# A change to a kernel

A Trainium2 kernel in raw Bass. Each change is traced through the code before it is run; then its result is given, and at the end why.

## The inputs

From the reference program:

~~~python
kernel_name = 'mk_gps_d1_gnn_r8_19b7ab'
~~~

The reference program's inputs, by name, type and shape:

~~~text
x: float32 [2500, 256]
src: int32 [42500]
dst: int32 [42500]
edge_attr_18: float32 [42500, 18]
edge_attr_256: float32 [42500, 256]
edge_attr_54: float32 [42500, 54]
L0_gnn_w_f1a: float32 [54, 64]
L0_gnn_w_f1b: float32 [64, 256]
L0_gnn_w_f2a: float32 [18, 64]
L0_gnn_w_f2b: float32 [64, 256]
L0_gnn_c1_wl: float32 [256, 256]
L0_gnn_c1_bl: float32 [256]
L0_gnn_c1_wr: float32 [256, 256]
L0_gnn_c2_wl: float32 [256, 256]
L0_gnn_c2_bl: float32 [256]
L0_gnn_c2_wr: float32 [256, 256]
L0_gnn_lin1_w: float32 [256, 256]
L0_gnn_lin1_b: float32 [256]
L0_gnn_lin2_w: float32 [256, 256]
L0_gnn_lin2_b: float32 [256]
L0_gnn_cat_w: float32 [512, 256]
L0_gnn_cat_b: float32 [256]
L0_gnn_gn_w: float32 [256]
L0_gnn_gn_b: float32 [256]
L0_gnn_gn_ms: float32 [256]
L0_mix_wq: float32 [256, 256]
L0_mix_bq: float32 [256]
L0_mix_wk: float32 [256, 256]
L0_mix_bk: float32 [256]
L0_mix_wv: float32 [256, 256]
L0_mix_bv: float32 [256]
L0_mix_wo: float32 [256, 256]
L0_mix_bo: float32 [256]
L0_ffn_W_gat: float32 [256, 16]
L0_ffn_att_src: float32 [4, 4]
L0_ffn_att_dst: float32 [4, 4]
L0_ffn_b_gat: float32 [16]
L0_ffn_ln_gamma: float32 [16]
L0_ffn_ln_beta: float32 [16]
L0_ffn_W1: float32 [4, 256, 512]
L0_ffn_b1: float32 [4, 512]
L0_ffn_W2: float32 [4, 512, 256]
L0_ffn_b2: float32 [4, 256]
L0_ffn_edge_index: int32 [2, 131072]
~~~

## The kernel

This version passes the check below. Parts that the changes do not touch are left out, as marked.

~~~python
from contextlib import ExitStack
import numpy as np
import concourse.bass as bass
from concourse import mybir
ALU = mybir.AluOpType
ACT = mybir.ActivationFunctionType
F32 = mybir.dt.float32
BF16 = mybir.dt.bfloat16
I32 = mybir.dt.int32
F22 = mybir.dt.float32r
AX = mybir.AxisListType.X
RMAX = bass.bass_isa.ReduceOp.max
P = 128
N = 2500
C = 256
NB = 125
T = N // NB
NW = 500
NC = N // NW
# ... lines 20 to 25 left out
NWIN = NCH
# ... lines 27 to 31 left out
MIXER = 8 * NC
E2 = 131072
EC = E2 // P
HEADS, NEXP = 4, 4
HE = HEADS * NEXP
# ... lines 37 to 50 stand in the diff
HID = 512
HM = HID // P
HALF = NW // 2
MAGIC = 12582912.0
EPS = 1e-5
class Steps:
    def __init__(self, eng, sem):
        self.eng, self.sem, self.base, self.k = eng, sem, 0, 0
    def did(self, ins):
        ins.then_inc(self.sem, 1)
        self.k += 1
    def settle(self):
        self.eng.wait_ge(self.sem, self.base + self.k)
    def then(self, ins):
        self.did(ins)
        self.settle()
    def restart(self, base):
        self.base, self.k = base, 0
def build(nc, x, src, dst, ea54, ea256, edges, wf1aT, wf1b, wlrT, lin, catw, vecs,
          wkv, bkv, wq, wo, wgat, atts, attd, bgat, lng, lnb,
          w1, b1, w2, b2, out):
    with ExitStack() as ctx:
        def sb(name, shape, dt=F32):
            return ctx.enter_context(nc.sbuf_tensor(name, shape, dt))
        def sem(name):
            return ctx.enter_context(nc.semaphore(name))
        psum = ctx.enter_context(nc.psum_tensor("psum", [P, 8, 512], F32))
        bank = [psum[:, i, :] for i in range(8)]
# ... lines 79 to 84 stand in the diff
        xT = sb("xT", [P, 2, N])
        ident = sb("ident", [P, P])
        iota = sb("iota", [P, DW])
        hmask = sb("hmask", [P, P])
        both = sb("both_windows", [P, WIN])
# ... lines 90 to 101 left out
        b1c = sb("b1c", [P, NEXP * HM])
        fbias = sb("fbias", [P, 4])
        key_total = sb("key_total", [P, 2])
        srt = sb("srt", [P, 8])
        small = sb("small", [P, 2 * NWIN])
        ared = sb("ared", [P, 2 * NWIN])
        cellf = sb("cellf", [P, 8])
        celli = sb("celli", [P, 8], I32)
# ... lines 110 to 113 left out
        second_feature = sb("second_feature", [P, NW])
        digit_pairs = sb("digit_pairs", [P, RB, 2], BF16)
        cnt_upper = sb("cnt_upper", [P, CCOLS], BF16)
        cnt_lower = sb("cnt_lower", [P, CCOLS], BF16)
        srci = sb("srci", [P, IDX, CT], I32)
# ... lines 119 to 124 stand in the diff
        feat = [fraw[:, FT * P * i:FT * P * i + FT * P].rearrange("p (t e) -> p t e", t=FT) for i in range(2)]
        parts = sb("parts", [P, 2 * CH], F22)
        wf = sb("filter_weights", [P, C])
        TU = 2 * DH * TS + DW
        values = [parts[:, TU * i:TU * i + 2 * DH * TS].rearrange("p (k d v) -> p k d v", k=2, d=DH) for i in range(2)]
        digit = [parts[:, TU * i + 2 * DH * TS:TU * i + TU] for i in range(2)]
# ... lines 131 to 172 left out
        Y = cut(low, 0, T, NEXP, C)
# ... lines 174 to 198 left out
        tab = cut(high, o, T, 24); o += T * 24
        td = cut(high, o, T, TD); o += T * TD
# ... lines 201 to 212 left out
        own_exp = cut(high, o, T, HEADS); o += T * HEADS
        last_exp = cut(high, o, T, HEADS); o += T * HEADS
        last = cut(high, o, 24); o += 24
# ... lines 216 to 218 left out
        logit_ends = cut(high, o, 16); o += 16
        logit_ends_all = cut(high, o, 16); o += 16
# ... lines 221 to 260 left out
        waits_passed = sem("waits_passed")
# ... lines 262 to 292 left out
        reduced_over_partitions = sem("reduced_over_partitions")
# ... lines 294 to 321 left out
        sum_rows_ready = sem("sum_rows_ready")
        expert_weights_loaded = [sem(f"expert_weights_loaded{i}") for i in range(2)]
        gat_vectors_loaded = sem("gat_vectors_loaded")
        gat_weights_ready = sem("gat_weights_ready")
# ... lines 326 to 331 stand in the diff
        slow_vector_steps = sem("slow_vector_steps")
        slow_sources_ready = sem("slow_sources_ready")
        slow_sources_gathered = sem("slow_sources_gathered")
        slow_maxima_by_partition = sem("slow_maxima_by_partition")
# ... lines 336 to 338 left out
        last_source_loaded = sem("last_source_loaded")
# ... lines 340 to 349 left out
        hidden_ready = sem("hidden_ready")
        expert_multiplied = sem("expert_multiplied")
# ... lines 352 to 359 left out
        last_arguments = sem("last_arguments")
        last_functions = sem("last_functions")
# ... lines 362 to 368 left out
        def over(v, *shape):
            return v.unsqueeze(len(shape) - 1).broadcast_to(shape)
        @block.sync
        def _(sp):
# ... lines 373 to 396 left out
            npass = sp.value_load(celli[0:1, 0:1], min_val=1, max_val=N // WIN + 1)
            with sp.Fori(0, npass) as p:
                with sp.Fori(0, NCH // IDX) as i:
                    for j in range(IDX):
# ... lines 401 to 403 left out
                        ft = ea54[bass.ds(c, 1)].rearrange("o f t p -> (o f) t p")
# ... lines 405 to 410 left out
                        sp.dma_start(srci[:, a, :], src[bass.ds(c + AHEAD, 1)].rearrange("o p t -> (o p) t")
                                     ).then_inc(indices_loaded[a], 16)
                        sp.dma_start(gate[j % DEPTH], ea256[bass.ds(c, 1)].rearrange("o p (t c) -> (o p) t c", t=CT)
                                     ).then_inc(gate_loaded[j % DEPTH], 16)
            sp.wait_ge(messages_summed, npass * (2 * NCH) + 2 * DEPTH)
            sp.dma_start(esrc, edges[0].rearrange("(p c) -> p c", p=P)).then_inc(second_edges_loaded, 16)
            sp.dma_start(edst, edges[1].rearrange("(p c) -> p c", p=P)).then_inc(second_edges_loaded, 16)
            for e in range(2):
                if e == 1:
# ... lines 420 to 425 stand in the diff
            sp.dma_start(attb[:, HE:2 * HE], attd.partition_broadcast(P)).then_inc(gat_vectors_loaded, 16)
            for i, v in enumerate((bgat, lng, lnb)):
                sp.dma_start(bgb[:, HE * i:HE * i + HE], v.partition_broadcast(P)).then_inc(gat_vectors_loaded, 16)
            sp.dma_start(b2b, b2.rearrange("e c -> (e c)").partition_broadcast(P)).then_inc(gat_vectors_loaded, 16)
            sp.wait_ge(tables_ready, 1)
            for b in ROWS:
                sp.dma_start(source_rows_d.rearrange("(t p) c -> p t c", p=NB)[b], tab[b, :, 0:TS]).then_inc(tables_stored, 16)
            sp.wait_ge(span_compared, 1)
            wide = sp.value_load(celli[0:1, 3:4], min_val=0, max_val=1)
            with sp.If(wide):
# ... lines 436 to 438 left out
                sp.dma_start(segment_maxima_d.rearrange("n h -> (n h)").unsqueeze(0), max_reduced[0:1, :]).then_inc(slow_maxima_stored, 16)
                sp.wait_ge(slow_maxima_stored, 16)
                sp.dma_start(segment_max[0:NB], segment_maxima_d.rearrange("(t p) h -> p t h", p=NB)).then_inc(slow_maxima_loaded, 16)
            sp.wait_ge(tables_ready, 2)
            for b in ROWS:
                sp.dma_start(dest_rows_d.rearrange("(t p) c -> p t c", p=NB)[b], td[b]).then_inc(tables_stored, 16)
            sp.wait_ge(tables_stored, 64)
            sp.dma_start(last[:, 0:TS], source_rows_d[N - 1, :].partition_broadcast(P)).then_inc(last_source_loaded, 16)
            for e in range(2, NEXP):
                sp.wait_ge(expert_multiplied, 2 + 2 * NC * (e - 1))
# ... lines 449 to 453 left out
            sp.dma_start(node_counts[0:NB], counts_d.rearrange("a b -> (a b)").rearrange("(t p) -> p t", p=NB),
                         allow_slow_non_contiguous=True).then_inc(counts_loaded, 16)
# ... lines 456 to 461 left out
        def _(pool):
# ... lines 463 to 471 left out
            pool.partition_all_reduce(ared[:, :], small[:, :], P, RMAX).then_inc(reduced_over_partitions, 1)
            pool.wait_ge(rows_stored, 32 * NC)
            pool.wait_ge(window_bases_ready, 1)
            npass = pool.value_load(celli[0:1, 0:1], min_val=1, max_val=N // WIN + 1)
            with pool.Fori(0, npass) as p:
                with pool.Fori(0, NCH // IDX) as i:
                    for j in range(IDX):
                        pool.wait_ge(indices_loaded[j], (p * (NCH // IDX) + i) * 16 + 16)
                        for h, tiles in enumerate((range(0, 4), range(4, CT))):
                            pool.wait_ge(messages_summed, p * (2 * NCH) + i * (2 * IDX) + (2 * j + h + 1))
                            pool.sem_inc(waits_passed, 1)
                            for t in tiles:
                                pool.indirect_dma_start(
                                    gath[j % DEPTH][:, t, :], None, xn_rows_d,
                                    bass.IndirectOffsetOnAxis(ap=srci[:, j, t:t + 1], axis=0)
                                ).then_inc(sources_gathered[j % DEPTH][h], 16)
# ... lines 488 to 494 stand in the diff
                pool.wait_ge(tables_stored, 32)
                with pool.Fori(0, EC) as c:
                    pool.wait_ge(slow_sources_ready, c + 1)
                    pool.sem_inc(waits_passed, 1)
                    pool.indirect_dma_start(srow, None, source_rows_d,
                                            bass.IndirectOffsetOnAxis(ap=sidx, axis=0)).then_inc(slow_sources_gathered, 16)
# ... lines 501 to 506 stand in the diff
                pool.sem_inc(waits_passed, 1)
                for t in range(G):
                    pool.indirect_dma_start(sources[b][:, t, :], None, source_rows_d,
                                            bass.IndirectOffsetOnAxis(ap=index[b][:, 0, t:t + 1], axis=0)).then_inc(round_gathered[b], 16)
                    pool.indirect_dma_start(dests[b][:, t, :], None, dest_rows_d,
                                            bass.IndirectOffsetOnAxis(ap=index[b][:, 1, t:t + 1], axis=0)).then_inc(round_gathered[b], 16)
            for r in range(ROUNDS):
                gathers(r, r % 2)
            with pool.Fori(0, rem) as r:
                gathers(r + ROUNDS, ROUNDS % 2)
            with pool.Fori(0, NC) as n:
                for h in range(2):
                    pool.wait_ge(last_expert_taken, n * 2 + (h + 1))
                    v = Y[0:NB, bass.ds(n * BW + 2 * h, 2), NEXP - 1, :]
                    pool.tensor_tensor(v, v, b2b[0:NB, C * (NEXP - 1):].unsqueeze(1).broadcast_to((NB, 2, C)),
                                       ALU.add).then_inc(last_expert_biased, 1)
        @block.tensor
        def _(pe):
# ... lines 525 to 661 left out
            with pe.Fori(0, NC) as n:
# ... lines 663 to 668 left out
                pe.sem_inc(waits_passed, 1)
# ... lines 670 to 711 left out
            pe.matmul(bank[6][0:DH * TS, 0:DW], zeros[:, 0:DH * TS], zeros, start=True, stop=True,
# ... lines 713 to 715 left out
            def tile_sums(r, i):
                pe.wait_ge(outer_ready, r * G + (i + 1))
                for k in range(2):
                    ins = pe.matmul(bank[6][0:DH * TS, 0:DW], values[i % 2][:, k].rearrange("p d v -> p (d v)"),
                                    digit[i % 2], start=False, stop=True, skip_group_check=True)
                ins.then_inc(outer_summed, 1)
            def quarter(r, k):
                pe.wait_ge(counts_ready, r * 4 + (k + 1))
                for t in range(QT):
                    ins = pe.matmul(bank[7][0:RB, 0:RB], upper_hot[k % 2][:, t // 2, :, t % 2],
                                    lower_hot[k % 2][:, t // 2, :, t % 2],
                                    start=False, stop=True, skip_group_check=True)
                ins.then_inc(counts_summed, 1)
                tile_sums(r, 2 * k)
                tile_sums(r, 2 * k + 1)
            def hidden(e, n, r, h):
                for mm in range(HM):
                    pe.wait_ge(hidden_ready, r * 8 + (h * 4 + mm + 1))
                    for k in range(2):
                        ins = pe.matmul(bank[mm][:, 0:HALF],
                                        W1s[e % 2][:, k, P * mm:P * mm + P],
                                        xT[:, k, bass.ds(n * NW + h * HALF, HALF)],
                                        start=(k == 0), stop=(k == 1))
                    ins.then_inc(hidden_multiplied, 1)
            def results(e, r, h):
                pe.wait_ge(hidden_ready, r * 8 + (h * 4 + 8))
                for b in range(2):
                    for k in range(HM):
                        ins = pe.matmul(bank[4 + h][0:NB, C * b:C * b + C], hid[h][:, k, NB * b:NB * b + NB],
                                        W2s[e % 2][:, k, :], start=(k == 0), stop=(k == HM - 1))
                ins.then_inc(expert_multiplied, 1)
            def step(e, n, with_round=True):
                r = n + e * NC
# ... lines 749 to 773 stand in the diff
                    tile_sums(i + ROUNDS, t)
            pe.wait_ge(value_sums_copied, 1)
            for b in range(BW):
                ins = pe.transpose(bank[7][0:NB, DH * TS * b:DH * TS * b + DH * TS],
                                   vsum[0:DH * TS, NB * b:NB * b + NB], ident[0:DH * TS, 0:DH * TS])
# ... lines 779 to 788 stand in the diff
            act.sem_inc(filters_multiplied, 4)
            act.sem_inc(messages_summed, 2 * DEPTH)
            act.sem_inc(window_copied, 2)
            act.sem_inc(window_added, 2)
            act.sem_inc(window_transposed, 2)
            act.sem_inc(outer_summed, 2)
            act.sem_inc(counts_summed, 2)
            act.sem_inc(expert_taken, 2)
            act.sem_inc(expert_multiplied, 2)
            act.sem_inc(hidden_ready, 4)
            act.sem_inc(dense_biased, 4)
            act.sem_inc(cat_taken, 2)
            act.sem_inc(cat_multiplied, 2)
            act.sem_inc(windows_moved, 1)
            act.sem_inc(attention_normalised, 2)
            act.sem_inc(mix_taken, 2)
            act.sem_inc(normaliser_taken, 2)
# ... lines 806 to 822 left out
            for t in range(T):
                act.wait_ge(kv_taken, t + 1)
                act.activation(kexp[0:NB, t % KV, :], kraw[0:NB, t % KV, :], ACT.Exp)
# ... lines 826 to 835 left out
            def mixer(p, i):
# ... lines 837 to 841 left out
                if k < 2:
                    act.activation(q_feature[k], bank[7][:, 0:NW], ACT.Exp, bias=col(CBQ, k))
# ... lines 844 to 852 left out
            npass = act.value_load(celli[0:1, 0:1], min_val=1, max_val=N // WIN + 1)
            def select(p, c, j):
                q = p * NCH + c
                act.wait_ge(messages_summed, q * 2 + 4)
                for t in range(CT):
                    ins = act.activation(sel[j][:, t, :], iota[:, 0:WIN], ACT.Abs,
                                         bias=nrel[:, bass.ds(c, 1), t:t + 1].rearrange("p o t -> p (o t)"))
# ... lines 860 to 870 left out
            with act.Fori(0, npass) as p:
# ... lines 872 to 887 left out
            with act.Fori(0, NC) as n:
# ... lines 889 to 893 left out
                for mm in range(2):
                    act.wait_ge(cat_multiplied, n * 2 + (mm + 3))
                    act.activation(HT[:, mm, bass.ds(n * NW, NW)], bank[4 + mm][:, 0:NW], ACT.Identity,
# ... lines 897 to 911 left out
            def exponents(r):
                act.wait_ge(logits_ready, r + 1)
                act.activation(weighted[:, :, HE:TS], edge_logit, ACT.Exp).then_inc(exponents_ready, 1)
            def gelus(e, r, h):
                act.wait_ge(expert_multiplied, r * 2 + (h + 1))
                for mm in range(HM):
# ... lines 918 to 943 stand in the diff
                    exponents(r + ROUNDS)
            act.wait_ge(outer_summed, rem * G + (G * ROUNDS + 2))
            act.copy(vsum[0:DH * TS, :], bank[6][0:DH * TS, 0:DW]).then_inc(value_sums_copied, 1)
            last_gelus(1)
            act.wait_ge(last_arguments, 2)
            act.activation(sd[0:NB, :], scores[0:NB, :, 0], ACT.Sqrt, bias=epsc[0:NB, :]).then_inc(last_functions, 1)
            last_results(1)
            last_gelus(2)
            act.wait_ge(last_arguments, 3)
            act.activation(gates[0:NB], gates[0:NB], ACT.Exp).then_inc(last_functions, 1)
# ... lines 954 to 958 left out
        def _(dve):
            st = Steps(dve, vector_steps)
            TT, TS1, STT = dve.tensor_tensor, dve.tensor_scalar, dve.scalar_tensor_tensor
# ... lines 962 to 966 left out
            st.settle()
# ... lines 968 to 971 left out
            def measure_windows():
                dve.wait_ge(destinations_loaded, 16)
                st.then(dve.tensor_copy(nrel[:, :, :], nrel[:, :, :].bitcast(I32)))
                st.did(dve.tensor_reduce(small[:, 0:NWIN], nrel_w, AX, ALU.min))
                dve.tensor_reduce(small[:, NWIN:2 * NWIN], nrel_w, AX, ALU.max)
                st.settle()
                dve.tensor_scalar(small[:, 0:NWIN], small[:, 0:NWIN], -1.0, None, ALU.mult).then_inc(windows_measured, 1)
            def measure(rows, g):
                for t in range(BW * g, BW * g + BW):
                    st.did(dve.bn_stats(stats[0:NB, t, :], rows[0:NB, t, :]))
                st.settle()
# ... lines 983 to 985 left out
            def normalise(rows, out_rows, k, g):
# ... lines 987 to 989 left out
                for t in range(BW * g, BW * g + BW):
                    TS1(out_rows[0:NB, t, :], rows[0:NB, t, :], mv[0:NB, t, 0:1], rs[0:NB, t:t + 1],
                        ALU.subtract, ALU.mult).then_inc(rows_normalised, 1)
# ... lines 993 to 998 left out
            def place_windows():
                dve.wait_ge(reduced_over_partitions, 1)
                st.did(TT(nrel_w, nrel_w, over(ared[:, 0:NWIN], P, NWIN, CT), ALU.add))
                st.then(TT(small[:, 0:NWIN], ared[:, NWIN:2 * NWIN], ared[:, 0:NWIN], ALU.add))
                st.then(dve.tensor_reduce(cellf[:, 0:1], small[:, 0:NWIN], AX, ALU.max))
                st.then(dve.tensor_copy(celli[:, 0:1], cellf[:, 0:1]))
                st.then(TS1(celli[:, 1:2], celli[:, 0:1], WIN.bit_length() - 1, None, ALU.arith_shift_right))
                st.did(TS1(celli[:, 0:1], celli[:, 1:2], 1.0, None, ALU.add))
                st.did(TS1(nrel[:, :, :], nrel[:, :, :], -1.0, None, ALU.mult))
                st.did(TS1(basef[:, :], ared[0:1, 0:NWIN], -1.0, None, ALU.mult))
                st.settle()
                dve.tensor_copy(basei[:, :], basef[:, :]).then_inc(window_bases_ready, 1)
            dve.wait_ge(weights_loaded[0], 16 * 2)
            def key_map(t):
                dve.wait_ge(k_exponent, t + 1)
                STT(kexp[0:NB, t % KV, :], kexp[0:NB, t % KV, :], 1.0, kraw[0:NB, t % KV, :],
# ... lines 1015 to 1054 left out
            def mixer(p, i):
                n, k = divmod(i, 8)
                m = p * NC + n
                if k < 2:
                    dve.wait_ge(q_exponent, m * 2 + (k + 1))
                    STT(q_feature[k], q_feature[k], 1.0, bank[7][:, 0:NW], ALU.min, ALU.add).then_inc(q_feature_ready, 1)
# ... lines 1061 to 1100 left out
            def add_window(p, c, w):
# ... lines 1102 to 1104 left out
                dve.sem_inc(waits_passed, 1)
                at = dve.value_load(basei[0:1, bass.ds(c, 1)], min_val=0, max_val=N)
                TT(hT[:, :, bass.ds(at, WIN)], hT[:, :, bass.ds(at, WIN)],
                   bank[6][:, 0:4 * WIN].rearrange("p (f w) -> p f w", f=4), ALU.add).then_inc(window_added, 1)
            U3 = NCH // DEPTH
            with dve.Fori(0, npass) as p:
# ... lines 1111 to 1117 left out
                st.did(TS1(nrel[:, :, :], nrel[:, :, :], float(WIN), None, ALU.add))
                st.then(TS1(basef[:, :], basef[:, :], float(WIN), float(N), ALU.add, ALU.min))
                st.settle()
# ... lines 1121 to 1123 left out
            def sort_step(st, s):
                st.did(dve.max(srt[:, :], ekey))
                st.settle()
                dve.sem_inc(waits_passed, 1)
                st.did(dve.match_replace(ekey, srt[:, :], ekey, 0.0))
                st.then(dve.tensor_copy(kbuf[:, bass.ds(s * 8, 8)], srt[:, :]))
                dve.sem_inc(waits_passed, 1)
            def leaky(n):
                for u in range(4):
                    dve.wait_ge(dense_biased, n * 4 + (u + 5))
                    STT(L[:, u, :], L[:, u, :], 0.1, L[:, u, :], ALU.mult, ALU.max).then_inc(dense_leaky, 1)
            def measure_features(n):
                dve.wait_ge(cat_taken, n * 2 + 4)
                for mm in range(2):
                    st.did(dve.bn_stats(gstat[:, mm, bass.ds(n, 1), :].rearrange("p o s -> p (o s)"),
                                        HT[:, mm, bass.ds(n * NW, NW)]))
# ... lines 1140 to 1143 left out
            st.then(TS1(emask, edst, float(N), None, ALU.is_lt))
            A, B = cnt_a[:, 0:EC], cnt_b[:, 0:EC]
            st.then(STT(A, esrc, float(N - 1), emask, ALU.is_ge, ALU.mult))
            st.did(TT(emask, emask, A, ALU.subtract))
            st.then(STT(ekey, edst, 4096.0, esrc, ALU.mult, ALU.add))
            st.did(STT(ekey, ekey, 1.0, emask, ALU.add, ALU.mult))
            dve.tensor_reduce(small[:, 0:1], emask, AX, ALU.add).then_inc(windows_measured, 1)
            st.then(STT(B, edst, 1.0, A, ALU.add, ALU.mult))
            dve.sem_inc(windows_measured, 1)
            st.then(TS1(cnt_a, cnt_b, -0.5, 1.0 / RB, ALU.add, ALU.mult))
            st.then(TS1(cnt_a, cnt_a, -0.5, MAGIC, ALU.add, ALU.add))
            st.then(TS1(cnt_a, cnt_a, -MAGIC, None, ALU.add))
            st.then(STT(cnt_b, cnt_a, -float(RB), cnt_b, ALU.mult, ALU.add))
            st.did(dve.tensor_copy(cnt_upper[:, :], cnt_a))
            st.then(TS1(cnt_lower[:, :], cnt_b, -1.0, None, ALU.add))
# ... lines 1159 to 1168 stand in the diff
            done = 0
            for n in range(1, NC):
                leaky(n)
# ... lines 1172 to 1177 stand in the diff
            st.restart(v0)
            st.settle()
            sort_steps, st = st, Steps(dve, vector_steps_second_half)
            dve.sem_inc(waits_passed, 1)
            for mm in range(2):
                st.did(dve.bn_aggr(gmv[:, mm, :], gstat[:, mm, :, :]))
            st.settle()
            st.then(STT(cols[:, 2 * CMU:2 * CMU + 2], gmv[:, :, 0], -1.0, cols[:, 2 * CGM:2 * CGM + 2],
# ... lines 1186 to 1200 left out
            def fold_logits():
                dve.wait_ge(gat_vectors_loaded, 16 * 7)
                for i in range(2):
                    for k in range(2):
                        st.did(TT(weighted.rearrange("p a b -> p (a b)")[:, (2 * i + k) * HE:(2 * i + k + 1) * HE], wg[:, k, 0:HE],
                                  attb[:, HE * i:HE * i + HE], ALU.mult))
                st.settle()
                for i in range(2):
                    for k in range(2):
                        ins = dve.tensor_reduce(wg[:, k, HE + 4 * i:HE + 4 * i + 4],
                                                weighted.rearrange("p a b -> p (a b)")[:, (2 * i + k) * HE:(2 * i + k + 1) * HE]
                                                .rearrange("p (h e) -> p h e", h=HEADS), AX, ALU.add)
# ... lines 1213 to 1226 left out
            with dve.Fori(0, srem) as s:
                sort_steps.restart(s * 3 + v0)
                sort_step(sort_steps, s + SORTED)
            sort_steps.restart(srem * 3 + v0)
            sort_steps.settle()
            dve.sem_inc(waits_passed, 1)
            dve.memset(zeros, 0.0).then_inc(sums_cleared, 1)
            dve.wait_ge(tables_multiplied, 1)
# ... lines 1235 to 1240 stand in the diff
            st.did(dve.tensor_copy(td[0:NB, :, 0:4], tab[0:NB, :, TS:24]))
# ... lines 1242 to 1249 stand in the diff
            dve.sem_inc(waits_passed, 1)
            wide = dve.value_load(celli[0:1, 3:4], min_val=0, max_val=1)
            with dve.If(wide):
                slow_steps = Steps(dve, slow_vector_steps)
                slow_steps.did(dve.memset(max_table_flat, 0.0))
                slow_steps.did(dve.tensor_scalar(niota[:, 0:P], iota[:, 0:P], 0.0, None, ALU.add))
                slow_steps.settle()
                for b in range(1, -(-N // P)):
                    w = min(P, N - P * b)
                    slow_steps.did(TS1(niota[:, P * b:P * b + w], iota[:, 0:w], float(P * b), None, ALU.add))
                dve.wait_ge(slow_edges_loaded, 32)
                slow_steps.settle()
                with dve.Fori(0, EC) as c:
                    slow_steps.restart(c * (4 + 2 * HEADS) + (1 + -(-N // P)))
                    slow_steps.settle()
                    slow_steps.did(dve.tensor_copy(sdf, sdst[:, bass.ds(c, 1)]))
                    slow_steps.then(dve.tensor_copy(srel[:, 0:1], ssrc[:, bass.ds(c, 1)]))
                    slow_steps.then(TS1(srel[:, 0:1], srel[:, 0:1], float(N - 1), None, ALU.min))
                    dve.tensor_copy(sidx, srel[:, 0:1]).then_inc(slow_sources_ready, 1)
                    dve.wait_ge(slow_sources_gathered, c * 16 + 16)
                    slow_steps.then(TT(srel, srow[:, HE:TS], logit_ends_all[:, 4:8], ALU.add))
                    for h in range(HEADS):
                        slow_steps.then(TS1(max_candidate, niota, sdf, srel[:, h:h + 1], ALU.is_equal, ALU.mult))
                        slow_steps.then(TT(max_table[:, :, h], max_table[:, :, h], max_candidate, ALU.max))
                dve.sem_inc(slow_maxima_by_partition, 1)
                dve.wait_ge(slow_maxima_loaded, 16)
                slow_steps.restart(EC * (4 + 2 * HEADS) + (1 + -(-N // P)))
                slow_steps.then(TT(segment_max[0:NB], segment_max[0:NB], logit_ends_all[0:NB, 4:8].unsqueeze(1).broadcast_to((NB, T, 4)), ALU.subtract))
                slow_steps.then(TT(segment_max[0:NB], segment_max[0:NB], tab[0:NB, :, HE:TS], ALU.max))
# ... lines 1279 to 1284 stand in the diff
                st.then(TS1(key_int, kbuf[:, bass.ds(r * G, G)], -1.0, None, ALU.add))
                st.did(TS1(index_b[:, 0], key_int, 4095, None, ALU.bitwise_and))
                st.then(TS1(dest_int, key_int, 12, None, ALU.arith_shift_right))
                st.did(TS1(index_b[:, 0], index_b[:, 0], float(N - 1), None, ALU.min))
                st.did(TS1(digits_b[:, 0], dest_int, 0.5, 1.0 / DW, ALU.add, ALU.mult))
                st.then(TS1(index_b[:, 1], dest_int, 0.0, None, ALU.max))
                st.then(TS1(digits_b[:, 0], digits_b[:, 0], -0.5, MAGIC, ALU.add, ALU.add))
                st.then(TS1(digits_b[:, 0], digits_b[:, 0], -MAGIC, None, ALU.add))
                STT(digits_b[:, 1], digits_b[:, 0], -float(DW), dest_int, ALU.mult, ALU.add).then_inc(round_indices_ready, 1)
            def logits(r, b, use):
                dve.wait_ge(round_gathered[b], use * (32 * G))
                st.then(TT(edge_logit, sources[b][:, :, HE:TS], dests[b][:, :, 0:4], ALU.add))
                st.then(STT(edge_logit, edge_logit, 0.2, edge_logit, ALU.mult, ALU.max))
                TT(edge_logit, edge_logit, dests[b][:, :, 4:8], ALU.subtract).then_inc(logits_ready, 1)
            def weigh(r, b, following, first=False):
                dve.wait_ge(round_indices_ready, r + 1)
                if not first:
                    dve.wait_ge(outer_ready, r * G)
                st.did(TT(upper_digit_hot, over(digits[b][:, 0], P, G, DH), iota[:, 0:DH].unsqueeze(1).broadcast_to((P, G, DH)), ALU.is_equal))
                st.did(dve.tensor_copy(lower_digit, digits[b][:, 1]))
                dve.wait_ge(exponents_ready, r + 1)
                st.then(TT(weighted[:, :, 0:HE].rearrange("p t (h e) -> p t h e", h=HEADS),
                           sources[b][:, :, 0:HE].rearrange("p t (h e) -> p t h e", h=HEADS),
                           over(weighted[:, :, HE:TS], P, G, HEADS, NEXP), ALU.mult))
# ... lines 1309 to 1311 left out
                st.then(TT(weighted_parts[:, :, 1, :].bitcast(F22), weighted, weighted_parts[:, :, 0, :], ALU.subtract))
            def tile(r, i):
                dve.wait_ge(outer_summed, r * G + (i + 1))
                TS1(digit[i % 2], iota[:, :], lower_digit[:, i:i + 1], None, ALU.is_equal)
                TT(values[i % 2], upper_digit_hot[:, i:i + 1, :].unsqueeze(3).broadcast_to((P, 2, DH, TS)),
                   weighted_parts[:, i, :, :].unsqueeze(2).broadcast_to((P, 2, DH, TS)), ALU.mult).then_inc(outer_ready, 1)
            def quarter(r, k):
                dve.wait_ge(counts_summed, r * 4 + (k + 1))
                for buf, of in ((upper_hot[k % 2], cnt_upper), (lower_hot[k % 2], cnt_lower)):
                    pairs = of[:, bass.ds(r * (4 * QT) + k * QT, QT)].rearrange("p (q s) -> p q s", s=2)
                    ins = TT(buf, pairs.unsqueeze(2).broadcast_to((P, QT // 2, RB, 2)),
                             digit_pairs[:, :, :].unsqueeze(1).broadcast_to((P, QT // 2, RB, 2)), ALU.is_equal)
                ins.then_inc(counts_ready, 1)
                tile(r, 2 * k)
# ... lines 1326 to 1339 stand in the diff
                for h in range(2):
                    dve.wait_ge(expert_multiplied, r * 2 + (h + 3))
# ... lines 1342 to 1347 stand in the diff
                for k in range(4):
                    quarter(r, k)
# ... lines 1350 to 1357 stand in the diff
                tile(ROUNDS, t)
            v0 = st.k
            with dve.If(rem - 1):
                with dve.Fori(1, rem) as r:
                    st.restart(r * per_round + (v0 - per_round))
                    logits(r + ROUNDS, ROUNDS % 2, r + (ROUNDS // 2 + 1))
                    weigh(r + ROUNDS, ROUNDS % 2, r + (ROUNDS + 1))
                    assert st.k == per_round
                    for t in range(G):
                        tile(r + ROUNDS, t)
            st.restart(rem * per_round + (v0 - per_round))
            dve.wait_ge(last_functions, 2)
            dve.wait_ge(counts_loaded, 16)
            st.did(TT(last_exp[R], last_exp[R], over(node_counts[R], NB, T, 4), ALU.mult))
            h4 = lambda v: v.rearrange("p t (h e) -> p t h e", h=HEADS)
            st.then(TT(h4(f1[R]), h4(tab[R, :, 0:HE]), over(own_exp[R], NB, T, HEADS, NEXP), ALU.mult))
            st.did(TT(own_exp[R], own_exp[R], last_exp[R], ALU.add))
            st.then(TT(h4(f2[R]), last[R, 0:HE].unsqueeze(1).broadcast_to((NB, T, HE)).rearrange("p t (h e) -> p t h e", h=HEADS),
                       over(last_exp[R], NB, T, HEADS, NEXP), ALU.mult))
            dve.wait_ge(value_sums_transposed, 1)
            st.then(dve.tensor_copy(agg[R].rearrange("p (d b) v -> p d b v", d=DH),
                                    bank[7][R, 0:T * TS].rearrange("p (b d v) -> p d b v", b=BW, d=DH)))
            st.did(TT(agg[R, :, 0:HE], agg[R, :, 0:HE], f1[R], ALU.add))
            st.then(TT(agg[R, :, HE:TS], agg[R, :, HE:TS], own_exp[R], ALU.add))
            st.did(TT(agg[R, :, 0:HE], agg[R, :, 0:HE], f2[R], ALU.add))
            st.then(TS1(own_exp[R], agg[R, :, HE:TS], 1e-16, None, ALU.add))
            st.then(dve.reciprocal(own_exp[R], own_exp[R]))
            st.then(TT(h4(f1[R]), h4(agg[R, :, 0:HE]), over(own_exp[R], NB, T, HEADS, NEXP), ALU.mult))
            def by_value(i):
                return bgb[R, HE * i:HE * i + HE].unsqueeze(1).broadcast_to((NB, T, HE))
            st.then(TT(f1[R], f1[R], by_value(0), ALU.add))
            st.then(dve.tensor_reduce(t1[R], f1[R], AX, ALU.add))
            st.then(TS1(t1[R], t1[R], -1.0 / HE, None, ALU.mult))
            st.then(TT(f1[R], f1[R], over(t1[R], NB, T, HE), ALU.add))
            st.then(TT(f2[R], f1[R], f1[R], ALU.mult))
            st.then(dve.tensor_reduce(t2[R], f2[R], AX, ALU.add))
            TS1(scores[R, :, 0], t2[R], 1.0 / HE, None, ALU.mult).then_inc(last_arguments, 1)
            dve.wait_ge(last_functions, 3)
            st.then(dve.reciprocal(t1[R], sd[R, :]))
            st.then(TT(f1[R], f1[R], over(t1[R], NB, T, HE), ALU.mult))
            st.then(TT(f1[R], f1[R], by_value(1), ALU.mult))
            st.then(TT(f1[R], f1[R], by_value(2), ALU.add))
            st.then(dve.tensor_reduce(scores[R], f1[R].rearrange("p t (h e) -> p t e h", h=HEADS), AX, ALU.add))
            st.did(TS1(scores[R], scores[R], 1.0 / HEADS, None, ALU.mult))
            st.then(dve.memset(rank[R], 0.0))
            for i in range(4):
                for j in range(i + 1, 4):
                    st.then(TT(t2[R], scores[R, :, i], scores[R, :, j], ALU.is_ge))
                    st.did(TT(rank[R, :, j], rank[R, :, j], t2[R], ALU.add))
                    st.did(TT(rank[R, :, i], rank[R, :, i], t2[R], ALU.subtract))
                    st.settle()
            for i in range(4):
                st.did(TS1(rank[R, :, i], rank[R, :, i], float(3 - i), None, ALU.add))
            st.then(dve.tensor_reduce(t1[R], scores[R], AX, ALU.max))
            TT(gates[R], scores[R], over(t1[R], NB, T, 4), ALU.subtract).then_inc(last_arguments, 1)
            dve.wait_ge(last_functions, 4)
            st.then(STT(gates[R], rank[R], 1.5, gates[R], ALU.is_lt, ALU.mult))
            st.then(dve.tensor_reduce(t1[R], gates[R], AX, ALU.add))
            st.then(dve.reciprocal(t1[R], t1[R]))
            st.then(TT(gates[R], gates[R], over(t1[R], NB, T, 4), ALU.mult))
            for g in range(NC):
                for e in range(NEXP):
                    if e == NEXP - 1:
                        dve.wait_ge(last_expert_biased, 2 * g + 2)
                    for b in range(BW):
                        t = g * BW + b
                        ins = STT(x_rows[R, t, :], Y[R, t, e, :], gates[R, t, e:e + 1], x_rows[R, t, :], ALU.mult, ALU.add)
                        if e == NEXP - 1 and b == BW - 1:
# ... lines 1426 to 1428 left out
                    if e < NEXP - 1:
                        st.settle()
# ... lines 1431 to 1469 left out
~~~

## The check

Each version is built for the chip and then run in the instruction-level simulator with its race detector on. The run must end, and the outputs must be finite and agree with the reference within bounds. A version can fail by a data race, a semaphore race, a deadlock, NaN or inf, wrong values, a read of memory that it has not written, or a refusal by the build. The simulator fills memory that was never written with NaN and refuses most reads of bytes that still belong to an earlier tile.

## Change 1, to the kernel above

~~~diff
--- before.py
+++ after.py
@@ -37,14 +37,17 @@
 TS = HE + HEADS
 TD = 2 * HEADS
 G = 8
-ROUNDS = NC * (NEXP - 1)
+ROUNDS = 12
+LEAD = 3
+STEPS = NC * (NEXP - 1)
 DW = 500
 DH = N // DW
-QT = 18
+QT = 22
 SAFE = 16.0
-SORTS = 4
-SORTED = SORTS * (NC - 1)
-SORT_BLOCKS = (0, 5, 5, 6, 0)
+SORT_BLOCKS = (0, 5, 5, 5, 0)
+SORTED = sum(SORT_BLOCKS)
+EVEN = 72
+TAIL = 8 * SORTED - EVEN
 KCAP = EC + 4 * G
 RB = 50
 CCOLS = 4 * QT * ROUNDS
@@ -79,6 +82,7 @@
         xn_rows_d = nc.dram_tensor("xn_rows", [N, C], F32).ap()
         source_rows_d = nc.dram_tensor("source_rows", [N, TS], F32).ap()
         dest_rows_d = nc.dram_tensor("dest_rows", [N, TD], F32).ap()
+        tails_d = nc.dram_tensor("tails", [2 * P, TAIL], F32).ap()
         counts_d = nc.dram_tensor("counts", [RB, RB], F32).ap()
         segment_maxima_d = nc.dram_tensor("segment_maxima", [N, HEADS], F32).ap()
         x_rows = sb("x_rows", [P, T, C])
@@ -119,6 +123,8 @@
         shared = sb("shared", [P, KCAP + 2 * CCOLS])
         kbuf = shared[:, 0:KCAP]
         cnt_a = shared[:, KCAP:KCAP + CCOLS]
+        tail = cnt_a[:, 0:TAIL]
+        tail_live = cnt_a[:, TAIL:2 * TAIL]
         cnt_b = shared[:, KCAP + CCOLS:KCAP + 2 * CCOLS]
         wsum = [shared[:, 4 * P * i:4 * P * i + 4 * P] for i in range(2)]
         fraw = shared[:, 8 * P:8 * P + 2 * FT * P]
@@ -326,6 +332,10 @@
         tables_multiplied = sem("tables_multiplied")
         logits_reduced = sem("logits_reduced")
         tables_ready = sem("tables_ready")
+        tails_sorted = sem("tails_sorted")
+        tails_stored = sem("tails_stored")
+        tails_loaded = sem("tails_loaded")
+        rounds_counted = sem("rounds_counted")
         tables_stored = sem("tables_stored")
         span_compared = sem("span_compared")
         slow_edges_loaded = sem("slow_edges_loaded")
@@ -420,6 +430,12 @@
                     sp.wait_ge(windows_measured, 3)
                 sp.dma_start(W1s[e], w1[e].rearrange("(k p) n -> p k n", p=P)).then_inc(expert_weights_loaded[e], 16)
                 sp.dma_start(W2s[e], w2[e].rearrange("(k p) n -> p k n", p=P)).then_inc(expert_weights_loaded[e], 16)
+            sp.wait_ge(tails_sorted, 1)
+            for i in range(2):
+                sp.dma_start(tails_d[P * i:P * i + P, :], kbuf[:, EVEN:EVEN + TAIL]).then_inc(tails_stored, 16)
+            sp.wait_ge(tails_stored, 32)
+            skewed = bass.AP(tails_d.tensor, 0, [[TAIL, P], [2 * TAIL + 1, TAIL]])
+            sp.dma_start(tail, skewed, allow_slow_non_contiguous=True).then_inc(tails_loaded, 16)
             sp.wait_ge(sum_by_feature_ready, NC)
             sp.dma_start(wg[:, :, 0:HE], wgat.rearrange("(k p) n -> p k n", p=P)).then_inc(gat_vectors_loaded, 16)
             sp.dma_start(attb[:, 0:HE], atts.partition_broadcast(P)).then_inc(gat_vectors_loaded, 16)
@@ -488,7 +504,7 @@
             pool.wait_ge(windows_measured, 2)
             pool.partition_all_reduce(ared[:, 0:1], small[:, 0:1], P, RMAX).then_inc(reduced_over_partitions, 1)
             pool.wait_ge(logits_reduced, 1)
-            pool.partition_all_reduce(logit_ends_all[:, 0:8], logit_ends[:, 0:8], P, RMAX).then_inc(reduced_over_partitions, 1)
+            pool.partition_all_reduce(logit_ends_all[:, 0:9], logit_ends[:, 0:9], P, RMAX).then_inc(reduced_over_partitions, 1)
             pool.wait_ge(span_compared, 1)
             wide = pool.value_load(celli[0:1, 3:4], min_val=0, max_val=1)
             with pool.If(wide):
@@ -501,6 +517,7 @@
                 pool.wait_ge(slow_maxima_by_partition, 1)
                 pool.partition_all_reduce(max_reduced, max_table_flat, P, RMAX).then_inc(slow_maxima_reduced, 1)
             pool.wait_ge(tables_stored, 64)
+            pool.wait_ge(rounds_counted, 1)
             rem = pool.value_load(celli[0:1, 2:3], min_val=1, max_val=(EC - G * ROUNDS) // G + 1)
             def gathers(r, b):
                 pool.wait_ge(round_indices_ready, r + 1)
@@ -749,25 +766,28 @@
                 for h in range(2):
                     hidden(e, n, r, h)
                 if with_round:
-                    quarter(r - 1, 0)
+                    quarter(r - LEAD, 0)
+                else:
+                    pe.wait_ge(tables_ready, 1)
                 for h in range(2):
                     pe.wait_ge(expert_taken, r * 2 + (h + 1))
                     results(e, r, h)
                     if with_round and h == 0:
-                        quarter(r - 1, 1)
-                        quarter(r - 1, 2)
+                        quarter(r - LEAD, 1)
+                        quarter(r - LEAD, 2)
                 if with_round:
-                    quarter(r - 1, 3)
+                    quarter(r - LEAD, 3)
             for e in range(NEXP - 1):
                 pe.wait_ge(expert_weights_loaded[e % 2], 32 * (e // 2 + 1))
                 if e == 0:
-                    step(0, 0, False)
-                with pe.Fori(0 if e else 1, NC) as n:
+                    with pe.Fori(0, LEAD) as n:
+                        step(0, n, False)
+                with pe.Fori(0 if e else LEAD, NC) as n:
                     step(e, n)
             e = NEXP - 1
             pe.wait_ge(expert_weights_loaded[e % 2], 32 * (e // 2 + 1))
-            step(e, 0)
-            pe.wait_ge(tables_ready, 2)
+            step(e, 0, False)
+            pe.wait_ge(rounds_counted, 1)
             rem = pe.value_load(celli[0:1, 2:3], min_val=1, max_val=(EC - G * ROUNDS) // G + 1)
             with pe.Fori(0, rem) as i:
                 for t in range(G):
@@ -779,10 +799,10 @@
             ins.then_inc(value_sums_transposed, 1)
             with pe.Fori(1, NC) as n:
                 for h in range(2):
-                    hidden(e, n, n + ROUNDS, h)
+                    hidden(e, n, n + STEPS, h)
                 for h in range(2):
                     pe.wait_ge(last_expert_taken, n * 2 + (h - 1))
-                    results(e, n + ROUNDS, h)
+                    results(e, n + STEPS, h)
         @block.scalar
         def _(act):
             act.sem_inc(messages_ready, 2)
@@ -918,26 +938,26 @@
                     act.wait_ge(hidden_multiplied, r * 8 + (h * 4 + mm + 1))
                     act.activation(hid[h][:, mm, :], bank[mm][:, 0:HALF],
                                    ACT.Gelu, bias=b1c[:, e * HM + mm:e * HM + mm + 1]).then_inc(hidden_ready, 1)
-            act.wait_ge(last_arguments, 1)
-            act.activation(own_exp[0:NB], own_exp[0:NB], ACT.Exp).then_inc(last_functions, 1)
-            act.activation(last_exp[0:NB], last_exp[0:NB], ACT.Exp).then_inc(last_functions, 1)
-            for e in range(NEXP - 1):
-                with act.Fori(0, NC) as n:
-                    for h in range(2):
-                        gelus(e, n + e * NC, h)
-                    exponents(n + e * NC)
+            for s in range(STEPS):
+                for h in range(2):
+                    gelus(s // NC, s, h)
+                if s == LEAD - 1:
+                    act.wait_ge(last_arguments, 1)
+                    act.activation(own_exp[0:NB], own_exp[0:NB], ACT.Exp).then_inc(last_functions, 1)
+                    act.activation(last_exp[0:NB], last_exp[0:NB], ACT.Exp).then_inc(last_functions, 1)
+                if s >= LEAD - 1:
+                    exponents(s - LEAD + 1)
             def last_gelus(n):
                 for h in range(2):
-                    gelus(NEXP - 1, ROUNDS + n, h)
+                    gelus(NEXP - 1, STEPS + n, h)
             def last_results(n):
                 for h in range(2):
-                    act.wait_ge(expert_multiplied, 2 * (ROUNDS + n) + h + 3)
+                    act.wait_ge(expert_multiplied, 2 * (STEPS + n) + h + 3)
                     act.copy(Y[0:NB, n * BW + 2 * h:n * BW + 2 * h + 2, NEXP - 1, :],
                              bank[4 + h][0:NB, :].rearrange("p (b c) -> p b c", b=2)).then_inc(last_expert_taken, 1)
             last_gelus(0)
             last_results(0)
-            exponents(ROUNDS)
-            act.wait_ge(tables_ready, 2)
+            act.wait_ge(rounds_counted, 1)
             rem = act.value_load(celli[0:1, 2:3], min_val=1, max_val=(EC - G * ROUNDS) // G + 1)
             with act.If(rem - 1):
                 with act.Fori(1, rem) as r:
@@ -1159,10 +1179,14 @@
             dve.wait_ge(reduced_over_partitions, 2)
             S0 = 8 * SORTED
             st.did(TS1(cellf[:, 1:2], ared[:, 0:1], 1.0 / 8, -(S0 - 7.5) / 8 - 0.5, ALU.mult, ALU.add))
-            st.then(TS1(cellf[:, 2:3], ared[:, 0:1], 1.0 / G, -(G * ROUNDS - G + 0.5) / G - 0.5, ALU.mult, ALU.add))
-            st.then(TS1(cellf[:, 1:3], cellf[:, 1:3], MAGIC, None, ALU.add))
-            st.then(TS1(cellf[:, 1:3], cellf[:, 1:3], -MAGIC, 1.0, ALU.add, ALU.max))
-            st.then(dve.tensor_copy(celli[:, 1:3], cellf[:, 1:3]))
+            st.settle()
+            st.then(TS1(cellf[:, 1:2], cellf[:, 1:2], MAGIC, None, ALU.add))
+            st.then(TS1(cellf[:, 2:3], cellf[:, 1:2], -MAGIC, None, ALU.add))
+            st.did(TS1(cellf[:, 1:2], cellf[:, 2:3], 1.0, None, ALU.max))
+            st.did(TS1(cellf[:, 4:5], cellf[:, 2:3], 0.5, None, ALU.is_gt))
+            st.then(TS1(cellf[:, 2:3], cellf[:, 2:3], float((S0 - G * ROUNDS) // G), None, ALU.add))
+            st.did(TT(cellf[:, 4:5], cellf[:, 4:5], cellf[:, 2:3], ALU.mult))
+            st.then(dve.tensor_copy(celli[:, 1:2], cellf[:, 1:2]))
             dve.sem_inc(waits_passed, 1)
             srem = dve.value_load(celli[0:1, 1:2], min_val=1, max_val=EC // 8 - SORTED)
             measure_features(0)
@@ -1172,6 +1196,19 @@
                 for s in range(done, done + SORT_BLOCKS[n]):
                     sort_step(st, s)
                 done += SORT_BLOCKS[n]
+                if n == NC - 2:
+                    dve.sem_inc(tails_sorted, 1)
+                if n == NC - 1:
+                    dve.wait_ge(tails_loaded, 16)
+                    st.then(TS1(tail_live, tail, 0.5, None, ALU.is_gt))
+                    st.did(dve.tensor_reduce(small[:, 1:2], tail_live, AX, ALU.add))
+                    st.settle()
+                    for s in range(TAIL // 8):
+                        dve.sem_inc(waits_passed, 1)
+                        st.then(dve.max(srt[:, :], tail))
+                        dve.sem_inc(waits_passed, 1)
+                        st.did(dve.match_replace(tail, srt[:, :], tail, 0.0))
+                        st.then(dve.tensor_copy(kbuf[:, EVEN + 8 * s:EVEN + 8 * s + 8], srt[:, :]))
                 measure_features(n)
             assert done == SORTED
             v0 = v0 + st.k
@@ -1235,6 +1272,7 @@
             dve.tensor_copy(tab[0:NB], bank[4][0:NB, 0:24 * T].rearrange("p (t c) -> p t c", t=T)).then_inc(tables_ready, 1)
             dve.wait_ge(tables_ready, 1)
             st.then(dve.memset(logit_ends, -3e38))
+            st.did(dve.tensor_copy(logit_ends[:, 8:9], small[:, 1:2]))
             st.did(dve.tensor_reduce(logit_ends[0:NB, 0:4], tab[0:NB, :, HE:TS].rearrange("p t h -> p h t"), AX, ALU.max))
             st.then(dve.tensor_reduce(logit_ends[0:NB, 4:8], tab[0:NB, :, HE:TS].rearrange("p t h -> p h t"), AX, ALU.min))
             TS1(logit_ends[0:NB, 4:8], logit_ends[0:NB, 4:8], -1.0, None, ALU.mult).then_inc(logits_reduced, 1)
@@ -1242,8 +1280,8 @@
             dve.wait_ge(reduced_over_partitions, 3)
             st.then(TT(td[0:NB, :, 4:8], tab[0:NB, :, TS:24],
                        logit_ends_all[0:NB, 0:4].unsqueeze(1).broadcast_to((NB, T, 4)), ALU.add))
-            st.then(TT(logit_ends[:, 8:12], logit_ends_all[:, 0:4], logit_ends_all[:, 4:8], ALU.add))
-            st.then(dve.tensor_reduce(cellf[:, 3:4], logit_ends[:, 8:12], AX, ALU.max))
+            st.then(TT(logit_ends[:, 12:16], logit_ends_all[:, 0:4], logit_ends_all[:, 4:8], ALU.add))
+            st.then(dve.tensor_reduce(cellf[:, 3:4], logit_ends[:, 12:16], AX, ALU.max))
             st.then(TS1(cellf[:, 3:4], cellf[:, 3:4], SAFE, None, ALU.is_gt))
             dve.tensor_copy(celli[:, 3:4], cellf[:, 3:4]).then_inc(span_compared, 1)
             dve.wait_ge(span_compared, 1)
@@ -1279,6 +1317,13 @@
                 slow_steps.then(TT(td[0:NB, :, 4:8], tab[0:NB, :, TS:24], segment_max[0:NB], ALU.add))
             STT(td[0:NB, :, 4:8], td[0:NB, :, 4:8], 0.2, td[0:NB, :, 4:8], ALU.mult, ALU.max).then_inc(tables_ready, 1)
             dve.wait_ge(tables_ready, 2)
+            st.then(TS1(cellf[:, 5:6], logit_ends_all[:, 8:9], 1.0 / G, (EVEN - G * ROUNDS + 3.5) / G, ALU.mult, ALU.add))
+            st.then(TS1(cellf[:, 5:6], cellf[:, 5:6], MAGIC, None, ALU.add))
+            st.then(TS1(cellf[:, 5:6], cellf[:, 5:6], -MAGIC, 1.0, ALU.add, ALU.max))
+            st.then(TT(cellf[:, 5:6], cellf[:, 5:6], cellf[:, 4:5], ALU.max))
+            dve.tensor_copy(celli[:, 2:3], cellf[:, 5:6]).then_inc(rounds_counted, 1)
+            dve.wait_ge(rounds_counted, 1)
+            dve.sem_inc(waits_passed, 1)
             rem = dve.value_load(celli[0:1, 2:3], min_val=1, max_val=(EC - G * ROUNDS) // G + 1)
             def prepare(r, b):
                 index_b, digits_b = index[b], digits[b]
@@ -1326,14 +1371,7 @@
                 tile(r, 2 * k + 1)
             prepare(0, 0)
             prepare(1, 1)
-            dve.wait_ge(last_source_loaded, 16)
             R = slice(0, NB)
-            st.did(TT(own_exp[R], tab[R, :, HE:TS], tab[R, :, TS:24], ALU.add))
-            st.then(TT(last_exp[R], tab[R, :, TS:24], last[R, HE:TS].unsqueeze(1).broadcast_to((NB, T, 4)), ALU.add))
-            st.did(STT(own_exp[R], own_exp[R], 0.2, own_exp[R], ALU.mult, ALU.max))
-            st.then(STT(last_exp[R], last_exp[R], 0.2, last_exp[R], ALU.mult, ALU.max))
-            st.did(TT(own_exp[R], own_exp[R], td[R, :, 4:8], ALU.subtract))
-            TT(last_exp[R], last_exp[R], td[R, :, 4:8], ALU.subtract).then_inc(last_arguments, 1)
             per_round = 15
             def take(e, n):
                 r = n + e * NC
@@ -1342,6 +1380,16 @@
                     TT(Y[0:NB, bass.ds(n * BW + 2 * h, 2), e, :], bank[4 + h][0:NB, :].rearrange("p (b c) -> p b c", b=2),
                        b2b[0:NB, C * e:C * e + C].unsqueeze(1).broadcast_to((NB, 2, C)), ALU.add).then_inc(expert_taken, 1)
             take(0, 0)
+            take(0, 1)
+            dve.wait_ge(last_source_loaded, 16)
+            st.did(TT(own_exp[R], tab[R, :, HE:TS], tab[R, :, TS:24], ALU.add))
+            st.then(TT(last_exp[R], tab[R, :, TS:24], last[R, HE:TS].unsqueeze(1).broadcast_to((NB, T, 4)), ALU.add))
+            st.did(STT(own_exp[R], own_exp[R], 0.2, own_exp[R], ALU.mult, ALU.max))
+            st.then(STT(last_exp[R], last_exp[R], 0.2, last_exp[R], ALU.mult, ALU.max))
+            st.did(TT(own_exp[R], own_exp[R], td[R, :, 4:8], ALU.subtract))
+            TT(last_exp[R], last_exp[R], td[R, :, 4:8], ALU.subtract).then_inc(last_arguments, 1)
+            for s in range(2, LEAD):
+                take(0, s)
             logits(0, 0, 1)
             weigh(0, 0, 2, first=True)
             for r in range(ROUNDS):
@@ -1350,8 +1398,7 @@
                     if k == 1:
                         logits(r + 1, (r + 1) % 2, (r + 1) // 2 + 1)
                 weigh(r + 1, (r + 1) % 2, r + 3 if r + 3 <= ROUNDS else ROUNDS + 1 if r + 1 == ROUNDS else None)
-                if r + 1 < ROUNDS:
-                    take((r + 1) // NC, (r + 1) % NC)
+                take((r + LEAD) // NC, (r + LEAD) % NC)
             dve.wait_ge(counts_summed, 4 * ROUNDS + 2)
             dve.tensor_copy(pair_counts[0:RB, 0:RB], bank[7][0:RB, 0:RB]).then_inc(counts_copied, 1)
             for t in range(G):
~~~

### Trace

1. The hunks, in order.
 - Constants: ROUNDS 15→12, LEAD=3, STEPS=15, QT 18→22, SORT_BLOCKS now sums to 15, EVEN=72, TAIL=48, CCOLS 1080→1056.
 - New DRAM tensor `tails_d` [256,48]. `tail` and `tail_live` are columns 0:48 and 48:96 of `cnt_a`. Four semaphores are new.
 - SP: stores `kbuf[:, 72:120]` twice, then loads a skewed view into `tail`.
 - Pool: the all-reduce widens to 9 columns, and `rem` waits for `rounds_counted`.
 - PE: quarters lag by LEAD, and plain steps wait for `tables_ready`.
 - ACT: an unrolled loop over STEPS, with the two Exp calls moved to s=2.
 - DVE: new `cellf` arithmetic, the tail re-sort, `logit_ends` columns 8:9 and 12:16, `celli[:, 2:3]` written late, `own_exp` block moved, takes shifted.

2. Shapes. 4*22*12 = 1056 covers the 1024 count columns, and QT stays even for the pairs. `upper_hot` and `lower_hot` are allocated in left-out lines. If they follow QT they grow by 4*50*2 = 400 bytes per buffer, 1600 in all, while `shared` shrinks by 192. The space total cannot be formed.

3. Does the skewed read stay in bounds? Element (p,j) is 48p+97j, which is row p+2j, column j. The largest is 127*48+47*97 = 10655, below 12288. For each j the rows run through all 128 partitions once, because the second copy supplies the wrap. No key is lost or doubled. About 6144 one-element descriptors over 16 engines is 384 each, far below the 65,535 that the Trainium skill's DMA page allows.

4. Ordering of the tail. At n=3 the running total is 5+5+5 = 15, so columns 0..119 are written. `sort_step` ends in `st.then`, so `dve.sem_inc(tails_sorted, 1)` follows a settle, which also covers the earlier read of `cnt_a` by `tensor_copy(cnt_upper...)`. SP waits for `tails_stored` 32, the full count of both DMAs, before the skewed load. DVE waits for `tails_loaded` 16 before reading `tail` or rewriting `kbuf[:, 72:120]`. All of these pairs are ordered.

5. Can SP and DVE block each other? SP reaches `wait_ge(tails_sorted, 1)` after the weights of e=1, whose printed gate `windows_measured` 3 is fed before the sort blocks. The tail load precedes `sum_by_feature_ready`, so DVE at n=4 needs nothing behind that wait. The printed lines show no cycle.

6. The re-sort: six trips of `max`, `match_replace` and copy fill 72..119. Each trip settles before the next writes `srt` or reads `tail`. `small[:, 1:2]` is made before `tail` is consumed, and the pool's read of `small[:, 0:1]` is finished by `reduced_over_partitions` 2.

7. Round count. k rounds (a-116.5)/8: a=120 gives 0 and a=121 gives 1. `cellf[:, 4:5]` becomes (k>0)*(k+3), since (120-96)/8 = 3. The live count m gives (m-20.5)/8: m=24 gives 0, raised to 1; m=25 gives 1; m=33 gives 2. Thus 12+rem rounds cover 72+m, or 120+8k when k>0. With k=0 and m=48, rem is 3 and the look-ahead prepare reads columns 120..127, which the one compulsory extra sort step writes.

8. Is the in-place update of `cellf[:, 2:3]` safe? Two `st.did` instructions read it and the following TS1 rewrites it with no settle between. This is a write after reads on one engine. The Trainium skill calls VectorE a strict FIFO, and its warning about missing waits measures read-after-write staleness. The later `cellf[:, 4:5]` product comes after `st.then`. A small doubt about the detector remains.

9. `logit_ends`: the memset settles, the copy into 8:9 and the reductions are settled before `logits_reduced`, and the pool reads 0:9 only. Sums go to 12:16 after `reduced_over_partitions` 3. Both tiles have 16 columns. Column 8 is filled on all 128 partitions.

10. `celli[:, 2:3]` is written with `then_inc(rounds_counted, 1)`. Pool, PE, ACT and DVE each wait for it before `value_load`. SP loads column 3 only.

11. Start of the pipeline. `expert_taken`, `expert_multiplied` begin at 2 and `hidden_ready` at 4. Gelus for s=0,1 need nothing from `logits`. `take(0,0)` needs `expert_multiplied` 3,4 and `take(0,1)` needs 5,6; results of r=1 need `expert_taken` 3,4, which `take(0,0)` gives. ACT does gelus(2) (needs 5,6), then waits for `last_arguments` 1, sent after `take(0,1)`. `take(0,2)` needs 7,8: PE results of r=2 need `expert_taken` 5,6 and gelus(2), both earlier. Then `logits(0)` releases exponents(0). This closes.

12. Middle, r=3 on PE. `hidden` h=0 needs `hidden_ready` 25..28 = 4+24. h=1 needs 29..32, from gelus(3,0), which follows exponents(0). `quarter(0,0)` has its inputs, since DVE's first two quarters pass on the initial 2. Results need `expert_taken` 7,8 = 2+6. `logits(1)` comes after DVE's quarter k=1, feeding exponents(1) after gelus(3).

13. End. PE steps 3..14 run rounds 0..11. DVE's last take is 11+3 = 14. `exponents(12)` is s=14, matching the removed `exponents(ROUNDS)`. Step 15 needs `expert_taken` 31,32 = 2+30. DVE waits for `counts_summed` 50 = 48+2. The last expert's later trips use n+STEPS, so their numbers stay 15+n.

14. Does the new even ROUNDS break the two buffers? Round 12 uses buffer 0 with use 7, after six even rounds; the remainder's r=1 waits for use 1+7 = 8. `weigh(10)` prepares 12 into buffer 0, `weigh(11)` prepares none, and `weigh(12)` prepares 13 into 0. The parity is right.

15. What did the old ACT gate on `last_arguments` protect? It kept gelus, hence results into banks 4 and 5, behind the table copy from `bank[4]`. `pe.wait_ge(tables_ready, 1)` now orders that directly. Early writes of `hid` could matter if its bytes alias something live; its placement is left out.

16. Weighing. The riskiest new access is the early results write into `bank[4]`, closed by the `tables_ready` wait, with the tail traffic next, closed by the three tail semaphores. Residual risk lies in SBUF space, in `hid`'s placement and in other uses of ROUNDS in left-out lines. The forecast is a pass.

Verdict before the run: it passes the check (chance of passing: 75 in 100).

### Result

The version passed the check. It also gave the right result on a Trainium2 chip.

## Why change 1 passed

A near version failed with a data race:

~~~text
PsumBankConflict: PSUM bank conflict (core 0): PE WRITE(psum) and the earlier DVE READ(psum) both use PSUM bank 4, partitions 0-31, and nothing orders them: the earlier instruction is DVE instruction #771 and engine PE is only synchronized with DVE instructions through #770.
Prior Instruction I-10680 : DVE TensorCopy wait:S[tables_multiplied]>=1 out=[dt.float32@high_set+9216:[[13440, 125], [1, 480]]] in=[dt.float32@psum_set+2048:[[4096, 125], [1, 480]]]  update:S[tables_ready]++1
[cut]
~~~

From that version to this one:

~~~diff
--- before.py
+++ after.py
@@ -768,4 +768,6 @@
                 if with_round:
                     quarter(r - LEAD, 0)
+                else:
+                    pe.wait_ge(tables_ready, 1)
                 for h in range(2):
                     pe.wait_ge(expert_taken, r * 2 + (h + 1))
~~~

The place most easily broken is bank 4. DVE empties it with `dve.tensor_copy(tab[0:NB], bank[4][0:NB, 0:24 * T]...).then_inc(tables_ready, 1)`, and expert `results` write `bank[4 + h]`.

Before the change, ACT's `act.wait_ge(last_arguments, 1)` stood ahead of every gelu. DVE sends that increment after the table copy, and `results` waits on `hidden_ready` from those gelus, so bank 4 was protected indirectly. The change moves that wait behind the gelus of s=0 to 2. The first `results` then needs, beyond PE's earlier waits and the loaded weights, only gelus, which wait for PE's own hidden products, and `expert_taken`, whose first two counts ACT adds at the start.

In `step`, the `else` branch with `pe.wait_ge(tables_ready, 1)` restores the order directly. The near version lacks just those two lines. Its message names a PE write and the DVE TensorCopy of 480 columns (24*20) that increments `tables_ready`, on bank 4. The PE instruction is not printed; it is likely the first `results` matmul of expert 0.

The rule comes from the message and the Trainium skill's PSUM page: two engines may not access one bank and quadrant at once, so something must order them. The chip run also gave the right result for the passing version; no chip run of the near version is shown.

The trace in hindsight. The forecast was right, and step 15 decided it: it names the lost ACT gate, the bank 4 copy and the new wait. Step 11's trace of the first trips shows why nothing else holds the first `results` back.

Step 10 is false in "SP loads column 3 only": SP also runs `npass = sp.value_load(celli[0:1, 0:1], ...)`, so it loads columns 0 and 3. Its point stands, since SP never loads column 2 in the printed lines. Step 12 is too broad in "DVE's first two quarters pass on the initial 2": the first does, but of the second only its `counts_summed` wait does, since its tiles wait for `outer_summed` 3 and 4, which PE's `quarter(0, 0)` gives. Its conclusion stands, since `quarter(0, 0)` needs only DVE's first quarter.

Steps 2 and 15 rested on left-out allocations (the space total, the placement of `hid`); step 14 on the left-out buffer choice inside `weigh`. The pass settles these under the checker for the paths that this run took, with step 8's write-after-read doubt; the chip run adds a right result there.

To carry over. When a change moves a wait on one engine later, list what that wait ordered indirectly, PSUM banks reused by a third engine included, and find the line that now orders each pair.
